# A change to a kernel

A Trainium2 kernel in Tile for eight cores. Each change is traced through the code before it is run; then its result is given, and at the end why.

## The inputs

From the reference program:

~~~python
kernel_name = 'mk_adaln_d1_jaxref_r8_5d3679'
~~~

The reference program's inputs, by name, type and shape, before any split over the cores:

~~~text
L0_attn_x: bfloat16 [4, 1024, 256]
L0_attn_ln1_w: bfloat16 [256]
L0_attn_in_proj_w: bfloat16 [4256, 256]
L0_attn_conv_w: bfloat16 [2176, 1, 4]
L0_attn_conv_b: bfloat16 [2176]
L0_attn_A_log: bfloat16 [32]
L0_attn_D_param: bfloat16 [32]
L0_attn_dt_bias: bfloat16 [32]
L0_attn_mnorm_w: bfloat16 [2048]
L0_attn_out_proj_w: bfloat16 [256, 2048]
L0_attn_ln2_w: bfloat16 [256]
L0_attn_mlp_in_w: bfloat16 [2048, 256]
L0_attn_mlp_out_w: bfloat16 [256, 1024]
L0_ffn_weight: bfloat16 [256, 256]
L0_ffn_rram_variation: bfloat16 [256, 256]
L0_c: bfloat16 [4, 256]
L0_wmod: bfloat16 [256, 1536]
~~~

## The kernel

This version passes the check below. Parts that the changes do not touch are left out, as marked.

~~~python
import functools
from concourse import mybir
import concourse.bass as bass
from concourse.libnrt import (
    PhysicalAddress,
    get_dma_mask_from_physical,
    logical_to_physical_core_id,
    TRN2_NUM_CORES_PER_NODE,
)
from concourse.kernels.custom_comms.operand import DstId, remote_transfer
BF = mybir.dt.bfloat16
F32 = mybir.dt.float32
F16 = mybir.dt.float16
ALU = mybir.AluOpType
AF = mybir.ActivationFunctionType
AX = mybir.AxisListType
def input_shard_spec():
    ab = ("core_a", "core_b")
    return {
        "L0_attn_x": (ab, None, None),
        "L0_c": (ab, None),
        "L0_attn_A_log": ("hbm",),
        "L0_attn_D_param": ("hbm",),
        "L0_attn_dt_bias": ("hbm",),
        "L0_attn_mnorm_w": ("hbm",),
        "L0_attn_out_proj_w": (None, "hbm"),
    }
@functools.cache
def _phys(slot):
    return [
        logical_to_physical_core_id(lg, slot, trn_type="TRN2")
        for lg in range(TRN2_NUM_CORES_PER_NODE)
    ]
def _route(arm, rank_to):
    ph = _phys(arm.node_id_4 & 1)
    lg = ph.index(arm.pa.phys)
    dst = ph[lg - lg % 8 + rank_to]
    pa = PhysicalAddress.from_phys(dst)
    return DstId(rid=pa.rid, pnc=pa.pnc), get_dma_mask_from_physical(arm.pa.phys, dst)
def _mask_to(arm, rank_from, rank_to):
    ph = _phys(arm.node_id_4 & 1)
    lg = ph.index(arm.pa.phys)
    base = lg - lg % 8
    return get_dma_mask_from_physical(ph[base + rank_from], ph[base + rank_to])
def _rank(arm):
    ph = _phys(arm.node_id_4 & 1)
    return ph.index(arm.pa.phys) % 8
def kernel(tc, ins, outs):
    nc = tc.nc
    V, S, G, T = nc.vector, nc.scalar, nc.gpsimd, nc.tensor
# ... lines 51 to 54 left out
    ENG = mybir.EngineType
    es = ExitStack()
    with es:
        es.enter_context(tc.manual_schedule(engines={ENG.PE, ENG.Activation, ENG.DVE, ENG.Pool, ENG.SP}))
        P = es.enter_context(tc.sbuf_pool(name="const", bufs=1))
        W1 = es.enter_context(tc.sbuf_pool(name="w1", bufs=1))
        W2 = es.enter_context(tc.sbuf_pool(name="w2", bufs=2))
        W3 = es.enter_context(tc.sbuf_pool(name="w3", bufs=3))
        W4 = es.enter_context(tc.sbuf_pool(name="w4", bufs=3))
        XSP = es.enter_context(tc.sbuf_pool(name="xs", bufs=1))
        PG = es.enter_context(tc.psum_pool(name="pg", bufs=2))
        PX = es.enter_context(tc.psum_pool(name="px", bufs=3))
        PY = es.enter_context(tc.psum_pool(name="py", bufs=2))
        PD = es.enter_context(tc.psum_pool(name="pd", bufs=1))
        def pg(name="pg", dt=F32, n=512):
            return PG.tile([128, n], dt, name=name, tag="pg")
        BLK = [(0, 512), (512, 256), (768, 256)]
        NB = len(BLK)
        x = i_["x"]
        xT = XSP.tile([128, 2, 1024], BF, name="xT", tag="XS2")
        ipw = i_["in_proj_w"]
        wx = P.tile([128, 2, 1024], BF, name="wx")
        wz = P.tile([128, 2, 1024], BF, name="wz")
        wbc = P.tile([128, 2, 128], BF, name="wbc")
        wdt = P.tile([128, 2, 16], BF, name="wdt")
        wmod = XSP.tile([128, 2, 1536], BF, name="wmod", tag="XS3")
        wmv = i_["wmod"][:, :].rearrange("(k p) n -> p k n", p=128)
        hv = P.tile([16, 2], BF, name="hv")
        cw = P.tile([128, 9, 4], BF, name="cw")
        cb = P.tile([128, 9], BF, name="cb")
        cwd, cbd = i_["conv_w"], i_["conv_b"]
        wo = P.tile([128, 8, 256], BF, name="wo")
        wmi = P.tile([128, 2, 2048], BF, name="wmi")
        wmo = P.tile([128, 8, 256], BF, name="wmo")
        wf = W1.tile([128, 2, 256], BF, name="wf")
        wr = W1.tile([128, 2, 256], BF, name="wr")
        xown = [P.tile([128, 2, n // 2], BF, name="xown%d" % i) for i, (_, n) in enumerate(BLK)]
        hown = [P.tile([128, 2, n // 2], BF, name="hown%d" % i) for i, (_, n) in enumerate(BLK)]
        def vecload(name, src, cols, eng):
            t = P.tile([128, cols], BF, name=name)
            eng.dma_start(out=t[:], in_=src.rearrange("(k p) -> p k", p=128))
            return t
# ... lines 97 to 103 left out
        nc.scalar.dma_start(out=cw[:, 8, :], in_=cwd[2048:2176, :, :].rearrange("p o t -> p (o t)"))
        nc.scalar.dma_start(out=cb[:, 8:9], in_=cbd[2048:2176].unsqueeze(1))
        nc.sync.dma_start_transpose(out=wx[:], in_=ipw[bass.ds(q * 1024 + 2048, 1024), :])
        nc.sync.dma_start(out=hv[:, 0:1], in_=i_["A_log"][:].unsqueeze(1))
        nc.sync.dma_start(out=hv[:, 1:2], in_=i_["dt_bias"][:].unsqueeze(1))
        nc.sync.dma_start(
            out=cw[:, 0:8, :],
# ... lines 111 to 119 left out
        onesm = P.tile([128, 128], BF, name="onesm")
        V.memset(onesm[:], 1.0 / 256.0)
        epsc = P.tile([128, 2], F32, name="epsc")
        V.memset(epsc[:, 0:1], 1e-5)
        V.memset(epsc[:, 1:2], 1e-19)
        ident = P.tile([128, 128], BF, name="ident")
# ... lines 126 to 130 left out
        ones1 = P.tile([128, 128], BF, name="ones1")
        V.memset(ones1[:], 1.0)
        caus = P.tile([128, 64], F32, name="caus")
# ... lines 134 to 139 left out
        rmask = P.tile([128, 8, 64], BF, name="rmask")
        G.memset(rmask[:], 1.0)
        G.memset(rmask[:, :, 0:1], 0.0)
        KL8 = P.tile([128, 8, 192], F16, name="KL8")
        MV8 = P.tile([128, 8, 16, 64], F16, name="MV8")
        KL = [KL8[:, 4 * g : 4 * g + 4, :] for g in range(2)]
        MV = [MV8[:, 4 * g : 4 * g + 4, :, :] for g in range(2)]
        mk = P.tile([128, 64], F16, name="mk")
        mt = P.tile([128, 64], F16, name="mt")
        G.memset(mk[96:128, :], -20000.0)
        G.affine_select(out=mk[96:128, :], in_=mk[96:128, :], pattern=[[1, 64]], compare_op=ALU.is_ge,
                        fill=0.0, base=-2, channel_multiplier=-2)
        G.memset(mt[96:128, :], 1.0)
        G.affine_select(out=mt[96:128, :], in_=mt[96:128, :], pattern=[[1, 64]], compare_op=ALU.is_ge,
                        fill=0.0, base=0, channel_multiplier=-2)
        G.affine_select(out=mt[96:128, :], in_=mt[96:128, :], pattern=[[-1, 64]], compare_op=ALU.is_ge,
                        fill=0.0, base=1, channel_multiplier=2)
# ... lines 157 to 161 left out
        mhi = P.tile([128, 1], F32, name="mhi")
        mlo = P.tile([128, 1], F32, name="mlo")
        selr = P.tile([128, 16], F16, name="selr")
        idv = ident[:].rearrange("p (g e h) -> p g e h", e=2, h=16)
        V.tensor_reduce(out=mhi[:], in_=idv[:, :, 0, :], axis=AX.XY, op=ALU.add)
        V.tensor_reduce(out=mlo[:], in_=idv[:, :, 1, :], axis=AX.XY, op=ALU.add)
# ... lines 168 to 179 left out
        xn = P.tile([128, 2, 1024], BF, name="xn")
        xTs = P.tile([128, 2, 4, 8, 2, 64], BF, name="xTs")
        BT = P.tile([128, 1024], BF, name="BT")
        GC = P.tile([128, 2, 1024], BF, name="GC")
        sz = P.tile([128, 8, 1024], BF, name="sz")
        mod = P.tile([128, 12], F32, name="mod")
        ca1 = P.tile([128, 2], F32, name="ca1")
        sc = P.tile([128, 2], BF, name="sc")
        cf = P.tile([128, 2], F32, name="cf")
        def modcols(j0, j1):
            mp = pg("mp")
            for j in range(j0, j1):
                for kt in range(2):
                    T.matmul(
                        mp[:, j : j + 1], lhsT=wmod[:, kt, 128 * j : 128 * j + 128],
                        rhs=sc[:, kt : kt + 1], start=(kt == 0), stop=(kt == 1),
                    )
            V.tensor_copy(out=mod[:, j0:j1], in_=mp[:, j0:j1])
        def f32vec(name, src, cols):
            t = P.tile([128, cols], F32, name=name)
            V.tensor_copy(out=t[:], in_=src)
            return t
        def rsqrt(out, src, scale):
            lv = W1.tile([128, src.shape[-1]], F32, name="lv", tag="lv")
            S.activation(out=lv[:], in_=src, func=AF.Ln, bias=epsc[:, 0:1], scale=scale)
            S.activation(out=out, in_=lv[:], func=AF.Exp, scale=-0.5)
        nrm = [{}, {}]
        def n1(b):
            d = nrm[b]
            tk = slice(512 * b, 512 * b + 512)
            mean = pg("mean")
            for kt in range(2):
                T.matmul(mean[:], lhsT=onesm[:], rhs=xT[:, kt, tk], start=(kt == 0), stop=(kt == 1))
            d["xc"] = xc = W2.tile([128, 2, 512], BF, name="xc", tag="dty")
            d["sq"] = sq = W1.tile([128, 2, 512], BF, name="sq", tag="s%d" % b)
            for kt in range(2):
                V.tensor_tensor(out=xc[:, kt, :], in0=xT[:, kt, tk], in1=mean[:], op=ALU.subtract)
                S.activation(out=sq[:, kt, :], in_=xc[:, kt, :], func=AF.Square)
        def n2(b):
            d = nrm[b]
            xc, sq = d["xc"], d["sq"]
            var = pg("var")
            for kt in range(2):
                T.matmul(var[:], lhsT=onesm[:], rhs=sq[:, kt, :], start=(kt == 0), stop=(kt == 1))
            rs = W2.tile([128, 512], BF, name="rs")
            rsqrt(rs[:], var[:], 1.0)
            V.tensor_tensor(out=xc[:], in0=xc[:], in1=rs[:].unsqueeze(1).to_broadcast([128, 2, 512]), op=ALU.mult)
        def n3(b):
            d = nrm[b]
            xc = d["xc"]
            d["sq2"] = sq2 = W1.tile([128, 2, 512], BF, name="sq2", tag="s%d" % (2 + b))
            d["hT"] = hT = W1.tile([128, 2, 512], BF, name="hT", tag="s%d" % (4 + b))
            for kt in range(2):
                V.tensor_scalar(
                    out=hT[:, kt, :], in0=xc[:, kt, :], scalar1=ca1[:, kt : kt + 1],
                    scalar2=mod[:, kt : kt + 1], op0=ALU.mult, op1=ALU.add,
                )
                S.activation(out=sq2[:, kt, :], in_=hT[:, kt, :], func=AF.Square)
        def n4(b):
# ... lines 239 to 244 left out
            rs2 = W2.tile([128, 512], BF, name="rs2", tag="rs")
# ... lines 246 to 252 left out
        V.tensor_scalar(out=cf[:], in0=c_sb[:], scalar1=-1.0, scalar2=80.0, op0=ALU.mult, op1=ALU.min)
        S.activation(out=cf[:], in_=cf[:], func=AF.Exp)
        n1(0)
        n1(1)
        V.tensor_scalar(out=cf[:], in0=cf[:], scalar1=1.0, scalar2=None, op0=ALU.add)
        V.reciprocal(out=cf[:], in_=cf[:])
        V.tensor_tensor(out=sc[:], in0=cf[:], in1=c_sb[:], op=ALU.mult)
        modcols(0, 4)
        V.tensor_scalar(out=ca1[:], in0=mod[:, 2:4], scalar1=1.0, scalar2=None, op0=ALU.add)
# ... lines 262 to 264 left out
        for w in (wbc, wdt):
            for kt in range(2):
                V.tensor_scalar(out=w[:, kt, :], in0=w[:, kt, :], scalar1=ln1f[:, kt : kt + 1], scalar2=None, op0=ALU.mult)
        wdt8 = P.tile([128, 2, 8, 16], BF, name="wdt8")
        V.tensor_copy(out=wdt8[:], in_=wdt[:].unsqueeze(2).to_broadcast([128, 2, 8, 16]))
        wB2 = P.tile([128, 2, 2, 64], BF, name="wB2")
        wC2 = P.tile([128, 2, 2, 64], BF, name="wC2")
        V.tensor_copy(out=wB2[:], in_=wbc[:, :, 0:64].unsqueeze(2).to_broadcast([128, 2, 2, 64]))
        V.tensor_copy(out=wC2[:], in_=wbc[:, :, 64:128].unsqueeze(2).to_broadcast([128, 2, 2, 64]))
        halo = P.tile([128, 10, 3], BF, name="halo")
        dW = P.tile([128, 10, 4, 128], BF, name="dW", tag="big")
        dup = P.tile([128, 2, 2, 64], BF, name="dup")
        sel16 = P.tile([16, 8, 16], BF, name="sel16")
        cvec = P.tile([128, 5], BF, name="cvec")
        bcf = P.tile([128, 12], F32, name="bcf")
        Alog, dtb = bcf[:, 10:11], bcf[:, 11:12]
        V.tensor_copy(out=dup[:, 0, :, :], in_=ident[:, 0:64].unsqueeze(1).to_broadcast([128, 2, 64]))
        V.tensor_copy(out=dup[:, 1, :, :], in_=ident[:, 64:128].unsqueeze(1).to_broadcast([128, 2, 64]))
        V.tensor_copy(out=sel16[:], in_=ident[0:16, 0:16].unsqueeze(1).to_broadcast([16, 8, 16]))
        V.tensor_copy(out=cvec[:, 0:4], in_=cw[:, 8, :])
        V.tensor_copy(out=cvec[:, 4:5], in_=cb[:, 8:9])
        vp = pg("vp")
        for i in range(2):
            T.matmul(vp[:, 5 * i : 5 * i + 5], lhsT=dup[:, i, :, :].rearrange("p a b -> p (a b)"), rhs=cvec[:], start=True, stop=True)
        T.matmul(vp[:, 10:12], lhsT=sel16[:].rearrange("p a b -> p (a b)"), rhs=hv[:], start=True, stop=True)
        V.tensor_copy(out=bcf[:], in_=vp[:, 0:12])
        cwf = f32vec("cwf", cw[:].rearrange("p a b -> p (a b)"), 36)
        cbf = f32vec("cbf", cb[:, 0:8], 8)
        def conv_w(k, t):
            return bcf[:, 5 * (k - 8) + t : 5 * (k - 8) + t + 1] if k >= 8 else cwf[:, 4 * k + t : 4 * k + t + 1]
        def conv_b(k):
            return bcf[:, 5 * (k - 8) + 4 : 5 * (k - 8) + 5] if k >= 8 else cbf[:, k : k + 1]
        def diag(k, eng=None):
            for t in range(4):
                (eng or V).tensor_scalar(out=dW[:, k, t, :], in0=ident[:], scalar1=conv_w(k, t), scalar2=None, op0=ALU.mult)
        diag(8)
        n4(0)
# ... lines 302 to 305 left out
        Dv = P.tile([128, 8], BF, name="Dv")
        for e in range(2):
            nc.sync.dma_start(
                out=Dv[64 * e : 64 * e + 64, :],
                in_=i_["D_param"][:].rearrange("(k e) -> e k", e=2)[e : e + 1, :].to_broadcast([64, 8]),
            )
        nc.sync.dma_start(out=wmod[:, :, 512:1536], in_=wmv[:, :, 512:1536])
# ... lines 313 to 319 left out
        negA = P.tile([128, 1], F32, name="negA")
        cvn = [0]
        def cvt():
            cvn[0] += 1
            k = cvn[0] % 6
            if k < 3:
                return PX.tile([128, 512], F32, name="cv", tag="dps")
            if k < 5:
                return PY.tile([128, 512], F32, name="cv", tag="yp")
            return PD.tile([128, 512], F32, name="cv", tag="sp")
        def proj(lhs, tk, name):
            p = pg(name)
            for kt in range(2):
                T.matmul(p[:], lhsT=lhs(kt), rhs=xn[:, kt, tk], start=(kt == 0), stop=(kt == 1))
            return p
        def pre(k, b):
            tk = slice(512 * b, 512 * b + 512)
            if k < 8:
                p = proj(lambda kt: wx[:, kt, 128 * k : 128 * k + 128], tk, "pX")
            else:
                w = wB2 if k == 8 else wC2
                p = proj(lambda kt: w[:, kt, :, :].rearrange("p a b -> p (a b)"), tk, "pB")
            U = W4.tile([128, 515], BF, name="U", tag="U")
            if b == 0:
                V.memset(U[:, 0:3], 0.0)
            else:
                V.tensor_copy(out=U[:, 0:3], in_=halo[:, k, :])
            V.tensor_copy(out=U[:, 3:515], in_=p[:])
# ... lines 348 to 350 left out
        def conv(k, b, U):
            p = cvt()
            for t in range(4):
                T.matmul(p[:], lhsT=dW[:, k, t, :], rhs=U[:, t : t + 512], start=(t == 0), stop=(t == 3))
            tk = slice(512 * b, 512 * b + 512)
            if k < 8:
                S.activation(
                    out=xTs[:, b, k % 4, :, k // 4, :], in_=p[:].rearrange("p (c s) -> p c s", s=64),
                    func=AF.Silu, bias=conv_b(k),
                )
            elif k == 8:
                S.activation(out=BT[:, tk], in_=p[:], func=AF.Silu, bias=conv_b(8))
            else:
                S.activation(out=GC[64:128, 0, tk], in_=p[64:128, :], func=AF.Silu, bias=conv_b(9)[64:128, :])
                S.activation(out=GC[0:64, 1, tk], in_=p[0:64, :], func=AF.Silu, bias=conv_b(9)[0:64, :])
        def zpart(b, k):
            tk = slice(512 * b, 512 * b + 512)
            p = proj(lambda kt: wz[:, kt, 128 * k : 128 * k + 128], tk, "pZ")
            S.activation(out=sz[:, k, tk], in_=p[:], func=AF.Silu)
        XS = [None, None]
        def xtrans(b):
            XS[b] = [
                XSP.tile([128, 4, 8, 128], BF, name="XS%d" % (2 * b + a), tag="XS%d" % (2 * b + a)) for a in range(2)
            ]
            for a in range(2):
                nc.sync.dma_start_transpose(
                    out=XS[b][a][:].rearrange("p k c f -> p (k c) f"),
                    in_=xTs[:, b, :, :, :, :].rearrange("p k c a s -> p (k c a s)"),
                )
        dts = [{}, {}]
        def dt1(b):
            d = dts[b]
            tk = slice(512 * b, 512 * b + 512)
            dp = pg("dp")
            for kt in range(2):
                T.matmul(dp[:], lhsT=wdt8[:, kt, :, :].rearrange("p a b -> p (a b)"), rhs=xn[:, kt, tk], start=(kt == 0), stop=(kt == 1))
            d["y"] = y = W2.tile([128, 512], F32, name="dty", tag="dty")
            ay = W1.tile([128, 512], F32, name="day", tag="s%d" % b)
            S.activation(out=y[:], in_=dp[:], func=AF.Relu, bias=dtb)
            S.activation(out=ay[:], in_=dp[:], func=AF.Abs, bias=dtb)
            S.activation(out=ay[:], in_=ay[:], func=AF.Exp, scale=-1.0)
            S.activation(out=ay[:], in_=ay[:], func=AF.Ln, bias=1.0)
            G.tensor_tensor(out=y[:], in0=y[:], in1=ay[:], op=ALU.add)
            d["da"] = da = W1.tile([128, 512], F32, name="dda", tag="s%d" % (4 + b))
            G.tensor_scalar(out=da[:], in0=y[:], scalar1=negA[:], scalar2=-80.0, op0=ALU.mult, op1=ALU.max)
        def dt2(b):
            d = dts[b]
            y = d["y"]
            S.activation(out=y[32:64, :], in_=y[32:64, :], func=AF.Ln, bias=epsc[32:64, 1:2])
        def dt3(b):
            d = dts[b]
            y, da = d["y"], d["da"]
            cum = W1.tile([128, 512], F32, name="cum", tag="s%d" % (2 + b))
            V.tensor_tensor_scan(cum[:], rmask[:].rearrange("p a b -> p (a b)"), da[:], 0.0, op0=ALU.mult, op1=ALU.add)
            G.tensor_scalar(out=y[0:32, :], in0=cum[0:32, :], scalar1=-1.0, scalar2=None, op0=ALU.mult)
            G.tensor_copy(out=y[64:96, :], in_=cum[64:96, :])
            hi = W2.tile([128, 512], F16, name="hi", tag="aX")
            G.tensor_copy(out=hi[0:96, :], in_=y[0:96, :])
            G.tensor_tensor(out=y[0:96, :], in0=y[0:96, :], in1=hi[0:96, :], op=ALU.subtract)
            G.tensor_scalar(out=y[0:96, :], in0=y[0:96, :], scalar1=mlo[0:96, :], scalar2=None, op0=ALU.mult)
            vt = P.tile([128, 512], F16, name="val%d" % b)
            d["v"] = vt
            d["hi"] = hi
        def dt4(b):
            d = dts[b]
            vt, hi, y = d["v"], d["hi"], d["y"]
            V.scalar_tensor_tensor(out=vt[0:96, :], in0=hi[0:96, :], scalar=mhi[0:96, :], in1=y[0:96, :], op0=ALU.mult, op1=ALU.add)
        def fill(g, n=1):
            vt = dts[g // 2]["v"]
            g2 = 4 * (g % 2)
            sl = slice(64 * g2, 64 * g2 + 256 * n)
            G.tensor_copy(out=KL8[0:64, g2 : g2 + 4 * n, 64:128], in_=vt[0:64, sl].rearrange("p (c s) -> p c s", s=64))
            for h in range(16):
                nc.sync.dma_start(
                    out=MV8[64 + h : 96 : 16, g2 : g2 + 4 * n, h, :],
                    in_=vt[64 + h : 96 : 16, sl].rearrange("p (c s) -> p c s", s=64),
                )
        Btok = P.tile([128, 16, 64], BF, name="Btok")
        def gpart(b):
            gps = pg("gps")
            bps = PG.tile([128, 8, 64], BF, name="bps", tag="pg")
            for c8 in range(8):
                c = 8 * b + c8
                ck = slice(64 * c, 64 * c + 64)
                for hf in range(2):
                    T.matmul(
                        gps[64 * hf : 64 * hf + 64, 64 * c8 : 64 * c8 + 64], lhsT=BT[0:64, ck], rhs=GC[0:64, 1, ck],
                        start=True, stop=True, skip_group_check=True,
                    )
            for c8 in range(8):
# ... lines 441 to 446 left out
            for hf in range(2):
                rows = slice(64 * hf, 64 * hf + 64)
                V.tensor_tensor(
                    out=GC[rows, hf, tk].rearrange("p (c s) -> p c s", s=64),
                    in0=gps[rows, :].rearrange("p (c s) -> p c s", s=64),
                    in1=caus[rows, :].unsqueeze(1).to_broadcast([64, 8, 64]), op=ALU.mult,
                )
        Dvf = P.tile([128, 8], F32, name="Dvf")
        dD = P.tile([128, 8, 128], BF, name="dD")
        ln2f = P.tile([128, 2], F32, name="ln2f")
        mnf = P.tile([128, 8], F32, name="mnf")
        cb1 = P.tile([128, 2], F32, name="cb1")
        ga = P.tile([128, 2], F32, name="ga")
        gt = P.tile([128, 2], F32, name="gt")
        scb = P.tile([128, 2, 128], BF, name="scb")
        gbr = P.tile([128, 256], F32, name="gbr")
        wfin = P.tile([128, 2, 256], BF, name="wfin")
        def guard(out, src, tmp):
            V.tensor_scalar(out=tmp, in0=src, scalar1=0.0, scalar2=2.0, op0=ALU.is_ge, op1=ALU.mult)
            V.scalar_tensor_tensor(out=out, in0=src, scalar=-1.0, in1=src, op0=ALU.mult, op1=ALU.max)
            V.tensor_scalar(out=out, in0=out, scalar1=0.25, scalar2=None, op0=ALU.max)
            V.scalar_tensor_tensor(out=out, in0=tmp, scalar=-1.0, in1=out, op0=ALU.add, op1=ALU.mult)
        def late(i):
            if i == 0:
# ... lines 471 to 473 left out
                for k in range(4):
                    V.tensor_scalar(out=dD[:, k, :], in0=ident[:], scalar1=Dvf[:, k : k + 1], scalar2=None, op0=ALU.mult)
            elif i == 1:
                for k in range(4, 8):
                    V.tensor_scalar(out=dD[:, k, :], in0=ident[:], scalar1=Dvf[:, k : k + 1], scalar2=None, op0=ALU.mult)
            elif i == 3:
                modcols(4, 12)
                V.tensor_scalar(out=cb1[:], in0=mod[:, 8:10], scalar1=1.0, scalar2=None, op0=ALU.add)
                guard(ga[:], mod[:, 4:6], gt[:])
                V.tensor_copy(out=scb[:], in_=sc[:].unsqueeze(2).to_broadcast([128, 2, 128]))
            elif i == 4:
# ... lines 485 to 487 left out
                gbt = W1.tile([128, 256], F32, name="gbt", tag="s0")
                gbs = W1.tile([128, 256], F32, name="gbs", tag="s1")
# ... lines 490 to 497 left out
            elif i == 7:
                V.tensor_scalar(out=wmi[:, 0, :], in0=wmi[:, 0, :], scalar1=ln2f[:, 0:1], scalar2=None, op0=ALU.mult)
            elif i == 8:
                V.tensor_scalar(out=wmi[:, 1, :], in0=wmi[:, 1, :], scalar1=ln2f[:, 1:2], scalar2=None, op0=ALU.mult)
        def late_ffn():
            wq = W1.tile([128, 2, 256], F32, name="wq", tag="s4")
            wq2 = W1.tile([128, 2, 256], F32, name="wq2", tag="s5")
            G.tensor_scalar(out=wq[:], in0=wf[:], scalar1=0.2, scalar2=0.6, op0=ALU.is_gt, op1=ALU.mult)
            G.tensor_scalar(out=wq2[:], in0=wf[:], scalar1=-0.2, scalar2=-0.6, op0=ALU.is_lt, op1=ALU.mult)
            G.tensor_tensor(out=wq[:], in0=wq[:], in1=wq2[:], op=ALU.add)
            G.tensor_tensor(out=wq[:], in0=wq[:], in1=wr[:], op=ALU.add)
            return wq
        S.activation(out=negA[:], in_=Alog, func=AF.Exp)
        G.tensor_scalar(out=negA[:], in0=negA[:], scalar1=-1.0, scalar2=None, op0=ALU.mult)
        dt1(0)
        dt1(1)
# ... lines 514 to 516 left out
        order = [8, 9, 0, 4, 1, 5, 2, 6, 3, 7]
        prev = None
        for kt in range(2):
            V.tensor_scalar(out=wx[:, kt, :], in0=wx[:, kt, :], scalar1=ln1f[:, kt : kt + 1], scalar2=None, op0=ALU.mult)
        for i, k in enumerate(order):
            cur = (k, 0, pre(k, 0))
# ... lines 523 to 536 left out
        for kt in range(2):
            V.tensor_scalar(out=wz[:, kt, :], in0=wz[:, kt, :], scalar1=ln1f[:, kt : kt + 1], scalar2=None, op0=ALU.mult)
        prev = None
        for i, k in enumerate(order):
            cur = (k, 1, pre(k, 1))
# ... lines 542 to 553 left out
        V.scalar_tensor_tensor(
            out=wfin[:], in0=wq[:], scalar=-0.5, in1=gbr[:].unsqueeze(1).to_broadcast([128, 2, 256]),
            op0=ALU.mult, op1=ALU.mult,
        )
        gpart(1)
        for k in range(8):
            zpart(1, k)
        hFs = [P.tile([128, 512], F32, name="hF%d" % i) for i in range(2)]
        hG = P.tile([128, 512], F32, name="hG")
        front = {}
        def f_decay(c):
            kl, mv = KL[c // 4 % 2], MV[c // 4 % 2]
            E = W1.tile([128, 2, 512], BF, name="E", tag="s%d" % (c % 3))
            aS = W3.tile([128, 8], F32, name="aS", tag="aS")
            dN = W3.tile([128, 8], F32, name="dN", tag="dN")
            for a in range(2):
                dps = PX.tile([128, 512], F32, name="dps", tag="dps")
                lh = kl[:, c % 4, 64:192] if a == 0 else kl[:, c % 4, 0:128]
                T.matmul(
                    dps[:], lhsT=lh, rhs=mv[:, c % 4, 8 * a : 8 * a + 8, :].rearrange("p a b -> p (a b)"),
                    start=True, stop=True,
                )
                S.activation(out=E[:, a, :], in_=dps[:], func=AF.Exp)
                d63 = dps[:].rearrange("p (j t) -> p j t", t=64)
                so = 64 * a
                S.activation(out=aS[so : so + 64, :], in_=d63[so : so + 64, :, 63], func=AF.Exp)
                so = 64 - so
                S.activation(out=dN[so : so + 64, :], in_=d63[so : so + 64, :, 63], func=AF.Exp)
            front[c] = {"E": E, "aS": aS, "dN": dN}
        def f_mask(c):
            d = front[c]
            ck = slice(64 * c, 64 * c + 64)
            d["M"] = M = W1.tile([128, 2, 8, 64], BF, name="M", tag="s%d" % (3 + c % 2))
            V.tensor_tensor(
                out=M[:], in0=d["E"][:].rearrange("p a (j t) -> p a j t", t=64),
                in1=GC[:, :, ck].unsqueeze(2).to_broadcast([128, 2, 8, 64]), op=ALU.mult,
            )
        def f_scale(c):
            d = front[c]
            if c < 15:
                b, c8 = divmod(c, 8)
                d["aX"] = aX = W2.tile([128, 8, 64], BF, name="aX", tag="aX")
                G.tensor_tensor(
                    out=aX[:].rearrange("p (k e) f -> p k e f", e=2),
                    in0=XS[b][0][:, :, c8, :].rearrange("p k (e f) -> p k e f", e=2),
                    in1=d["aS"][:].rearrange("p (k e) -> p k e", e=2).unsqueeze(3).to_broadcast([128, 4, 2, 64]), op=ALU.mult,
                )
        def chunk_back(c):
            b, c8 = divmod(c, 8)
            d = front.pop(c)
            M, dN = d["M"], d["dN"]
            ck = slice(64 * c, 64 * c + 64)
            if c < 15:
                aX = d["aX"]
                sp = PD.tile([128, 512], F32, name="sp", tag="sp")
                T.matmul(sp[64:128, :], lhsT=Btok[0:64, c, :], rhs=aX[0:64, :, :].rearrange("p a b -> p (a b)"), start=True, stop=True)
                T.matmul(sp[0:64, :], lhsT=Btok[64:128, c, :], rhs=aX[64:128, :, :].rearrange("p a b -> p (a b)"), start=True, stop=True)
                hF = hFs[c % 2]
                if c > 0:
                    G.tensor_tensor(
                        out=hG[:].rearrange("p (j f) -> p j f", f=64), in0=hFs[1 - c % 2][:].rearrange("p (j f) -> p j f", f=64),
                        in1=dN[:].unsqueeze(2).to_broadcast([128, 8, 64]), op=ALU.mult,
                    )
                f_scale(c + 1)
                if c > 0:
                    V.tensor_tensor(out=hF[:], in0=hG[:], in1=sp[:], op=ALU.add)
                else:
                    V.tensor_copy(out=hF[:], in_=sp[:])
                nb, n8 = divmod(c + 1, 8)
                hv4 = hF[:].rearrange("p (k f) -> p k f", f=128)
                V.tensor_copy(out=XS[nb][0][64:128, :, n8, :], in_=hv4[64:128])
                S.activation(out=XS[nb][1][0:64, :, n8, :], in_=hv4[0:64], func=AF.Copy)
            yp = PY.tile([128, 8, 64], F32, name="yp", tag="yp")
            for k in range(8):
                T.matmul(yp[:, k, :], lhsT=dD[:, k, :], rhs=xTs[:, b, k % 4, c8, k // 4, :], start=(k == 0), stop=False, skip_group_check=True)
            for k in range(8):
                a, jj = divmod(k, 4)
                for e in range(2):
                    j = 2 * jj + e
                    T.matmul(
                        yp[64 * e : 64 * e + 64, k, :], lhsT=XS[b][a][:, jj, c8, 64 * e : 64 * e + 64], rhs=M[:, a, j, :],
                        start=False, stop=True, skip_group_check=True,
                    )
            d["yp"] = yp
            return yp
        gd = P.tile([64, 1024], BF, name="gd")
        def chunk_out(c, yp):
            b, c8 = divmod(c, 8)
            ck = slice(64 * c, 64 * c + 64)
            V.tensor_tensor(out=sz[:, :, ck], in0=yp[:], in1=sz[:, :, ck], op=ALU.mult)
        def chunk_sq(c):
            ck = slice(64 * c, 64 * c + 64)
            p = pg("gram")
            for k in range(8):
                T.matmul(p[0:64, 0:64], lhsT=sz[:, k, ck], rhs=sz[:, k, ck], start=(k == 0), stop=(k == 7))
            V.tensor_tensor(out=gd[:, ck], in0=p[0:64, 0:64], in1=ident[0:64, 0:64], op=ALU.mult)
        st = [P.tile([128, 2, 3, n // 2], BF, name="st%d" % i) for i, (_, n) in enumerate(BLK)]
        rv = [P.tile([128, 3, n // 2], BF, name="rv%d" % i) for i, (_, n) in enumerate(BLK)]
        own = [P.tile([128, 3, n // 2], BF, name="own%d" % i) for i, (_, n) in enumerate(BLK)]
        fin = [P.tile([128, n // 256, 256], BF, name="fin%d" % i) for i, (_, n) in enumerate(BLK)]
        gat = [nc.dram_tensor("gat%d" % i, [8, n // 256, 128, 256], BF) for i, (_, n) in enumerate(BLK)]
        def out_o(i, o):
            t0, n = BLK[i]
            p = pg("po")
            for k in range(8):
                T.matmul(p[:, 0:n], lhsT=wo[:, k, 128 * o : 128 * o + 128], rhs=sz[:, k, t0 : t0 + n], start=(k == 0), stop=(k == 7))
            S.activation(out=st[i][:, :, o, :], in_=p[:, 0:n].rearrange("p (u t) -> p u t", u=2), func=AF.Copy)
        def out_ss(i):
            t0, n = BLK[i]
            p = pg("pss")
            T.matmul(p[:, 0:n], lhsT=ones1[0:64, :], rhs=gd[:, t0 : t0 + n], start=True, stop=True)
            V.tensor_copy(out=st[i][:, :, 2, :], in_=p[:, 0:n].rearrange("p (u t) -> p u t", u=2))
        def exchange(i):
            sem = coll.sems[i]
            for arm in tc.SwitchCoreId([ENG.Pool], n=512):
                r = _rank(arm)
                dst, mask = _route(arm, r ^ 1)
                coll.remote_dma_fused(
                    [remote_transfer(dst_ids=[dst], dma_engine_mask=mask, remote_sem=sem.sem,
                                     src=st[i][:, 1 - r % 2, :, :], dst=rv[i][:])]
                )
                coll.wait_inc(sem, bin(_mask_to(arm, r ^ 1, r)).count("1"), acquire=[rv[i][:]])
            nc.sync.dma_start(out=own[i][:], in_=st[i][:, bass.ds(q, 1), :, :].squeeze(1))
        def mm2(p, lhs, rhs, n):
            for kt in range(n):
                T.matmul(p, lhsT=lhs(kt), rhs=rhs(kt), start=(kt == 0), stop=(kt == n - 1))
        def alloc(i):
            flat = XSP.tile([128, 4096], BF, name="pb%d" % i, tag="XS%d" % (1 - i % 2))
            known = {}
            pos = [0]
            def get(name, dt, *shape):
                if i % 2 == 0 and name in ("hg", "ao", "lt", "rsm"):
                    return W1.tile([128, *shape], dt, name=name, tag=name)
                if name not in known:
                    n = 1
                    for k in shape:
                        n *= k
                    n *= 2 if dt == F32 else 1
                    known[name] = flat[:, pos[0] : pos[0] + n]
                    pos[0] += n
                    assert pos[0] <= 4096
                v = known[name]
                v = v.bitcast(F32) if dt == F32 else v
                return v.rearrange("p (a b) -> p a b", a=shape[0]) if len(shape) == 2 else v
            return get
        def post(i):
            m = BLK[i][1] // 2
            al = alloc(i)
            LNE = "natural_log_exp_and_others"
            tot = al("tot", BF, 3, m)
            V.tensor_tensor(out=tot[:], in0=own[i][:], in1=rv[i][:], op=ALU.add)
            rsm = al("rsm", BF, m)
            rsqrt(rsm[:], tot[:, 2, :], 1.0 / 2048.0)
            yield
            xr = al("xr", BF, 2, m)
            V.tensor_tensor(out=xr[:], in0=tot[:, 0:2, :], in1=rsm[:].unsqueeze(1).to_broadcast([128, 2, m]), op=ALU.mult)
            V.tensor_tensor(out=xr[:], in0=xr[:], in1=hown[i][:], op=ALU.add)
            sq = al("sqp", BF, 2, m)
            S.activation(out=sq[:], in_=xr[:], func=AF.Square)
            yield
            p = pg("pv")
            mm2(p[:, 0:m], lambda k: onesm[:], lambda k: sq[:, k, :], 2)
            rsx = al("rsm", BF, m)
            rsqrt(rsx[:], p[:, 0:m], 1.0)
            yield
            xn2 = al("xn2", BF, 2, m)
            V.tensor_tensor(out=xn2[:], in0=xr[:], in1=rsx[:].unsqueeze(1).to_broadcast([128, 2, m]), op=ALU.mult)
            yield
            hg = al("hg", BF, 8, m)
            S.preload_act_table_set("silu_and_others")
            w = 512 // m
            for k0 in range(0, 8, w):
                p1 = pg("pgate")
                p2 = PX.tile([128, 512], F32, name="pup", tag="dps")
# ... lines 728 to 733 left out
                sg = W2.tile([128, 512], BF, name="sg", tag="sg")
# ... lines 735 to 744 left out
            for o in range(2):
                V.scalar_tensor_tensor(
                    out=x1[:, o, :], in0=ao[:, o, :], scalar=ga[:, o : o + 1], in1=xown[i][:, o, :],
                    op0=ALU.mult, op1=ALU.add,
                )
            yield
            p = pg("pmean")
            mm2(p[:, 0:m], lambda k: onesm[:], lambda k: x1[:, k, :], 2)
            xc = al("xc2", BF, 2, m)
            V.tensor_tensor(out=xc[:], in0=x1[:], in1=p[:, 0:m].unsqueeze(1).to_broadcast([128, 2, m]), op=ALU.subtract)
            sq = al("sqp", BF, 2, m)
            S.activation(out=sq[:], in_=xc[:], func=AF.Square)
            yield
            p = pg("pvar")
            mm2(p[:, 0:m], lambda k: onesm[:], lambda k: sq[:, k, :], 2)
            rsl = al("rsm", BF, m)
            rsqrt(rsl[:], p[:, 0:m], 1.0)
            yield
            V.tensor_tensor(out=xc[:], in0=xc[:], in1=rsl[:].unsqueeze(1).to_broadcast([128, 2, m]), op=ALU.mult)
            h2 = al("h2", BF, 2, m)
            for kt in range(2):
                V.tensor_scalar(
                    out=h2[:, kt, :], in0=xc[:, kt, :], scalar1=cb1[:, kt : kt + 1],
                    scalar2=mod[:, 6 + kt : 7 + kt], op0=ALU.mult, op1=ALU.add,
                )
            lt = al("lt", BF, 2, m)
            V.tensor_scalar(out=lt[:], in0=h2[:], scalar1=-0.33, scalar2=None, op0=ALU.is_lt)
            V.tensor_scalar(out=h2[:], in0=h2[:], scalar1=0.33, scalar2=None, op0=ALU.is_gt)
            V.tensor_tensor(out=lt[:], in0=lt[:], in1=h2[:], op=ALU.subtract)
            yield
            p = pg("pf")
            nt = m // 128
            for tt in range(nt):
                o = p[:, 256 * tt : 256 * tt + 256]
                for kt in range(2):
                    T.matmul(o[:, 128 * kt : 128 * kt + 128], lhsT=x1[:, kt, 128 * tt : 128 * tt + 128], rhs=ident[:], start=(tt == 0 and kt == 0), stop=False, skip_group_check=True)
                for kt in range(2):
                    T.matmul(o, lhsT=lt[:, kt, 128 * tt : 128 * tt + 128], rhs=wfin[:, kt, :], start=False, stop=(kt == 1), skip_group_check=True)
            V.tensor_copy(out=fin[i][:], in_=p[:, 0 : 256 * nt].rearrange("p (a b) -> p a b", a=nt))
        def gather(i):
            t0, n = BLK[i]
            nt = n // 256
            sem = coll.sems[NB + i]
            od = outs[0]
            for arm in tc.SwitchCoreId([ENG.Pool, ENG.SP], n=512):
                r = _rank(arm)
                if r:
                    dst, mask = _route(arm, 0)
                    for tt in range(nt):
                        coll.remote_dma_fused(
                            [remote_transfer(dst_ids=[dst], dma_engine_mask=mask, remote_sem=sem.sem,
                                             src=fin[i][:, tt, :], dst=gat[i][r, tt, :, :])]
                        )
                    continue
                cnt = nt * sum(bin(_mask_to(arm, k, 0)).count("1") for k in range(1, 8))
                coll.wait_inc(sem, cnt, acquire=[gat[i][:, :, :, :]])
                nc.sync.dma_start(
                    out=od[0, t0 : t0 + n // 2, :].rearrange("(t p) d -> p t d", p=128), in_=fin[i][:]
                )
                nc.sync.dma_start(
                    out=od[0, t0 + n // 2 : t0 + n, :], in_=gat[i][1, :, :, :].rearrange("t p d -> (t p) d")
                )
                nc.sync.dma_start(
                    out=od[1:4, t0 : t0 + n, :],
                    in_=gat[i][2:8, :, :, :].rearrange("(b u) t p d -> b (u t p) d", u=2),
                )
        S.preload_act_table_set("natural_log_exp_and_others")
        f_decay(0)
        f_mask(0)
        f_scale(0)
        for a, rows in ((0, slice(64, 128)), (1, slice(0, 64))):
            V.memset(XS[0][a][rows, :, 0, :], 0.0)
        f_decay(1)
        coll = es.enter_context(
            tc.collective(
                replica_groups=[list(range(8))],
# ... lines 821 to 823 left out
        gens = {}
        def step(i):
            if i not in gens:
                gens[i] = post(i)
            next(gens[i], None)
        def mid(c):
            if c >= 10:
                step(0)
            if c >= 14:
                step(1)
        def after(c):
            if c == 3:
                fill(2)
            elif c == 7:
                fill(3)
                out_o(0, 0)
            elif c == 8:
                out_ss(0)
                out_o(0, 1)
            elif c == 9:
                exchange(0)
            elif c == 11:
                out_o(1, 0)
            elif c == 12:
                out_ss(1)
                out_o(1, 1)
                step(0)
            elif c == 13:
                exchange(1)
            elif c == 15:
                chunk_sq(15)
                step(1)
            if c >= 10 and c != 12:
                step(0)
        for c in range(16):
            if c + 2 < 16:
                f_decay(c + 2)
            yp = chunk_back(c)
            mid(c)
# ... lines 863 to 866 left out
            chunk_out(c, yp)
            after(c)
        out_ss(2)
        out_o(2, 0)
        out_o(2, 1)
        exchange(2)
        gather(0)
        for _ in range(7):
            step(1)
        gather(1)
        for _ in range(10):
            step(2)
        gather(2)
~~~

## The check

Each version is built for the chip and then run in the instruction-level simulator with its race detector on. The run must end, and the outputs must be finite and agree with the reference within bounds. A version can fail by a data race, a semaphore race, a deadlock, NaN or inf, wrong values, a read of memory that it has not written, or a refusal by the build. The simulator fills memory that was never written with NaN and refuses most reads of bytes that still belong to an earlier tile. Tile gives a tile its slot at its first write; tiles of one tag take their slots in the order in which the code first writes them, while other ready work may be reordered; a deadlock over slots is found when the kernel is built.

## Change 1, to the kernel above

~~~diff
--- before.py
+++ after.py
@@ -59,8 +59,7 @@
         P = es.enter_context(tc.sbuf_pool(name="const", bufs=1))
         W1 = es.enter_context(tc.sbuf_pool(name="w1", bufs=1))
         W2 = es.enter_context(tc.sbuf_pool(name="w2", bufs=2))
-        W3 = es.enter_context(tc.sbuf_pool(name="w3", bufs=3))
-        W4 = es.enter_context(tc.sbuf_pool(name="w4", bufs=3))
+        W4 = es.enter_context(tc.sbuf_pool(name="w4", bufs=5))
         XSP = es.enter_context(tc.sbuf_pool(name="xs", bufs=1))
         PG = es.enter_context(tc.psum_pool(name="pg", bufs=2))
         PX = es.enter_context(tc.psum_pool(name="px", bufs=3))
@@ -328,7 +327,7 @@
                 return PY.tile([128, 512], F32, name="cv", tag="yp")
             return PD.tile([128, 512], F32, name="cv", tag="sp")
         def proj(lhs, tk, name):
-            p = pg(name)
+            p = cvt() if name == "pZ" else pg(name)
             for kt in range(2):
                 T.matmul(p[:], lhsT=lhs(kt), rhs=xn[:, kt, tk], start=(kt == 0), stop=(kt == 1))
             return p
@@ -404,17 +403,18 @@
             V.tensor_tensor_scan(cum[:], rmask[:].rearrange("p a b -> p (a b)"), da[:], 0.0, op0=ALU.mult, op1=ALU.add)
             G.tensor_scalar(out=y[0:32, :], in0=cum[0:32, :], scalar1=-1.0, scalar2=None, op0=ALU.mult)
             G.tensor_copy(out=y[64:96, :], in_=cum[64:96, :])
-            hi = W2.tile([128, 512], F16, name="hi", tag="aX")
-            G.tensor_copy(out=hi[0:96, :], in_=y[0:96, :])
-            G.tensor_tensor(out=y[0:96, :], in0=y[0:96, :], in1=hi[0:96, :], op=ALU.subtract)
+            hi = W4.tile([128, 515], F16, name="hi", tag="U")
+            G.tensor_copy(out=hi[0:96, 0:512], in_=y[0:96, :])
+            G.tensor_tensor(out=y[0:96, :], in0=y[0:96, :], in1=hi[0:96, 0:512], op=ALU.subtract)
             G.tensor_scalar(out=y[0:96, :], in0=y[0:96, :], scalar1=mlo[0:96, :], scalar2=None, op0=ALU.mult)
             vt = P.tile([128, 512], F16, name="val%d" % b)
             d["v"] = vt
             d["hi"] = hi
+            del hi
         def dt4(b):
             d = dts[b]
             vt, hi, y = d["v"], d["hi"], d["y"]
-            V.scalar_tensor_tensor(out=vt[0:96, :], in0=hi[0:96, :], scalar=mhi[0:96, :], in1=y[0:96, :], op0=ALU.mult, op1=ALU.add)
+            V.scalar_tensor_tensor(out=vt[0:96, :], in0=hi[0:96, 0:512], scalar=mhi[0:96, :], in1=y[0:96, :], op0=ALU.mult, op1=ALU.add)
         def fill(g, n=1):
             vt = dts[g // 2]["v"]
             g2 = 4 * (g % 2)
@@ -561,11 +561,11 @@
         hFs = [P.tile([128, 512], F32, name="hF%d" % i) for i in range(2)]
         hG = P.tile([128, 512], F32, name="hG")
         front = {}
+        AHEAD = 4
+        HGV = (10, 11, 14, 15)
         def f_decay(c):
             kl, mv = KL[c // 4 % 2], MV[c // 4 % 2]
             E = W1.tile([128, 2, 512], BF, name="E", tag="s%d" % (c % 3))
-            aS = W3.tile([128, 8], F32, name="aS", tag="aS")
-            dN = W3.tile([128, 8], F32, name="dN", tag="dN")
             for a in range(2):
                 dps = PX.tile([128, 512], F32, name="dps", tag="dps")
                 lh = kl[:, c % 4, 64:192] if a == 0 else kl[:, c % 4, 0:128]
@@ -574,12 +574,20 @@
                     start=True, stop=True,
                 )
                 S.activation(out=E[:, a, :], in_=dps[:], func=AF.Exp)
-                d63 = dps[:].rearrange("p (j t) -> p j t", t=64)
-                so = 64 * a
-                S.activation(out=aS[so : so + 64, :], in_=d63[so : so + 64, :, 63], func=AF.Exp)
-                so = 64 - so
-                S.activation(out=dN[so : so + 64, :], in_=d63[so : so + 64, :, 63], func=AF.Exp)
-            front[c] = {"E": E, "aS": aS, "dN": dN}
+            front[c] = {"E": E}
+        aSs = P.tile([128, 16, 8], F32, name="aSs")
+        dNs = P.tile([128, 16, 8], F32, name="dNs")
+        aXs = {}
+        def f_small(g, n=1):
+            p = PX.tile([128, 2, 4 * n, 8], F32, name="small", tag="dps")
+            for a in range(2):
+                for c in range(4 * n):
+                    cc = 4 * (g % 2) + c
+                    lh = KL8[:, cc, 64:192] if a == 0 else KL8[:, cc, 0:128]
+                    T.matmul(p[:, a, c, :], lhsT=lh, rhs=MV8[:, cc, 8 * a : 8 * a + 8, 63], start=True, stop=True)
+            for a in range(2):
+                for t, so in ((aSs, 64 * a), (dNs, 64 - 64 * a)):
+                    S.activation(out=t[so : so + 64, 4 * g : 4 * g + 4 * n, :], in_=p[so : so + 64, a, :, :], func=AF.Exp)
         def f_mask(c):
             d = front[c]
             ck = slice(64 * c, 64 * c + 64)
@@ -589,39 +597,40 @@
                 in1=GC[:, :, ck].unsqueeze(2).to_broadcast([128, 2, 8, 64]), op=ALU.mult,
             )
         def f_scale(c):
-            d = front[c]
             if c < 15:
                 b, c8 = divmod(c, 8)
-                d["aX"] = aX = W2.tile([128, 8, 64], BF, name="aX", tag="aX")
+                aXs[c] = W4.tile([128, 515], BF, name="aX", tag="U")
+                aX = aXs[c][:, 0:512].rearrange("p (a b) -> p a b", b=64)
                 G.tensor_tensor(
-                    out=aX[:].rearrange("p (k e) f -> p k e f", e=2),
+                    out=aX.rearrange("p (k e) f -> p k e f", e=2),
                     in0=XS[b][0][:, :, c8, :].rearrange("p k (e f) -> p k e f", e=2),
-                    in1=d["aS"][:].rearrange("p (k e) -> p k e", e=2).unsqueeze(3).to_broadcast([128, 4, 2, 64]), op=ALU.mult,
+                    in1=aSs[:, c, :].rearrange("p (k e) -> p k e", e=2).unsqueeze(3).to_broadcast([128, 4, 2, 64]), op=ALU.mult,
                 )
         def chunk_back(c):
             b, c8 = divmod(c, 8)
             d = front.pop(c)
-            M, dN = d["M"], d["dN"]
+            M, dN = d["M"], dNs[:, c, :]
             ck = slice(64 * c, 64 * c + 64)
             if c < 15:
-                aX = d["aX"]
+                aXt = aXs.pop(c)
+                aX = aXt[:, 0:512].rearrange("p (a b) -> p a b", b=64)
                 sp = PD.tile([128, 512], F32, name="sp", tag="sp")
                 T.matmul(sp[64:128, :], lhsT=Btok[0:64, c, :], rhs=aX[0:64, :, :].rearrange("p a b -> p (a b)"), start=True, stop=True)
                 T.matmul(sp[0:64, :], lhsT=Btok[64:128, c, :], rhs=aX[64:128, :, :].rearrange("p a b -> p (a b)"), start=True, stop=True)
                 hF = hFs[c % 2]
                 if c > 0:
-                    G.tensor_tensor(
+                    (V if c in HGV else G).tensor_tensor(
                         out=hG[:].rearrange("p (j f) -> p j f", f=64), in0=hFs[1 - c % 2][:].rearrange("p (j f) -> p j f", f=64),
-                        in1=dN[:].unsqueeze(2).to_broadcast([128, 8, 64]), op=ALU.mult,
+                        in1=dN.unsqueeze(2).to_broadcast([128, 8, 64]), op=ALU.mult,
                     )
-                f_scale(c + 1)
+                f_scale(c + AHEAD)
                 if c > 0:
                     V.tensor_tensor(out=hF[:], in0=hG[:], in1=sp[:], op=ALU.add)
                 else:
                     V.tensor_copy(out=hF[:], in_=sp[:])
                 nb, n8 = divmod(c + 1, 8)
                 hv4 = hF[:].rearrange("p (k f) -> p k f", f=128)
-                V.tensor_copy(out=XS[nb][0][64:128, :, n8, :], in_=hv4[64:128])
+                S.activation(out=XS[nb][0][64:128, :, n8, :], in_=hv4[64:128], func=AF.Copy)
                 S.activation(out=XS[nb][1][0:64, :, n8, :], in_=hv4[0:64], func=AF.Copy)
             yp = PY.tile([128, 8, 64], F32, name="yp", tag="yp")
             for k in range(8):
@@ -652,12 +661,16 @@
         own = [P.tile([128, 3, n // 2], BF, name="own%d" % i) for i, (_, n) in enumerate(BLK)]
         fin = [P.tile([128, n // 256, 256], BF, name="fin%d" % i) for i, (_, n) in enumerate(BLK)]
         gat = [nc.dram_tensor("gat%d" % i, [8, n // 256, 128, 256], BF) for i, (_, n) in enumerate(BLK)]
-        def out_o(i, o):
+        pos = {}
+        def out_o(i, o, h=None):
             t0, n = BLK[i]
-            p = pg("po")
-            for k in range(8):
+            if h != 1:
+                pos[i, o] = pg("po")
+            p = pos[i, o]
+            for k in range(8) if h is None else range(4 * h, 4 * h + 4):
                 T.matmul(p[:, 0:n], lhsT=wo[:, k, 128 * o : 128 * o + 128], rhs=sz[:, k, t0 : t0 + n], start=(k == 0), stop=(k == 7))
-            S.activation(out=st[i][:, :, o, :], in_=p[:, 0:n].rearrange("p (u t) -> p u t", u=2), func=AF.Copy)
+            if h != 0:
+                S.activation(out=st[i][:, :, o, :], in_=p[:, 0:n].rearrange("p (u t) -> p u t", u=2), func=AF.Copy)
         def out_ss(i):
             t0, n = BLK[i]
             p = pg("pss")
@@ -809,9 +822,11 @@
                     in_=gat[i][2:8, :, :, :].rearrange("(b u) t p d -> b (u t p) d", u=2),
                 )
         S.preload_act_table_set("natural_log_exp_and_others")
+        f_small(0, 2)
         f_decay(0)
         f_mask(0)
-        f_scale(0)
+        for c in range(AHEAD):
+            f_scale(c)
         for a, rows in ((0, slice(64, 128)), (1, slice(0, 64))):
             V.memset(XS[0][a][rows, :, 0, :], 0.0)
         f_decay(1)
@@ -827,33 +842,32 @@
                 gens[i] = post(i)
             next(gens[i], None)
         def mid(c):
-            if c >= 10:
+            if c >= 11:
                 step(0)
-            if c >= 14:
-                step(1)
         def after(c):
-            if c == 3:
+            if c == 1:
                 fill(2)
-            elif c == 7:
+            elif c == 4:
+                f_small(2)
+            elif c == 5:
                 fill(3)
-                out_o(0, 0)
             elif c == 8:
+                f_small(3)
+                out_o(0, 0, 0)
+            elif c == 9:
+                out_o(0, 0, 1)
                 out_ss(0)
                 out_o(0, 1)
-            elif c == 9:
                 exchange(0)
-            elif c == 11:
+            elif c == 12:
                 out_o(1, 0)
-            elif c == 12:
+            elif c == 13:
                 out_ss(1)
                 out_o(1, 1)
-                step(0)
-            elif c == 13:
                 exchange(1)
             elif c == 15:
                 chunk_sq(15)
-                step(1)
-            if c >= 10 and c != 12:
+            if c >= 11 and c not in (12, 13):
                 step(0)
         for c in range(16):
             if c + 2 < 16:
@@ -870,10 +884,12 @@
         out_o(2, 0)
         out_o(2, 1)
         exchange(2)
+        for _ in range(12):
+            step(0)
         gather(0)
-        for _ in range(7):
+        for _ in range(12):
             step(1)
         gather(1)
-        for _ in range(10):
+        for _ in range(12):
             step(2)
         gather(2)
~~~

### Trace

1. Hunks in diff order.
 - Pools: W3 goes (tags aS, dN); W4 has `bufs=5` (tag U).
 - `proj`: "pZ" now uses `cvt()` (PSUM tags dps, yp, sp).
 - `dt3`/`dt4`: `hi` moves to W4 tag U, `[128, 515]` F16, columns 0:512 used.
 - `f_decay` loses the aS and dN activations; new const tiles `aSs`, `dNs` `[128, 16, 8]`, new `f_small`, `AHEAD = 4`, `HGV`.
 - `f_scale`: aX in tag U, held in `aXs`, scalar from `aSs[:, c, :]`.
 - `chunk_back`: `dNs[:, c, :]`, `f_scale(c + AHEAD)`, hG on V for three chunks, state copy to XS[nb][0] on ScalarE.
 - `out_o`: optional halves, with `pos` holding the pg tile.
 - Prologue: `f_small(0, 2)`, four `f_scale` calls.
 - `mid`/`after`: fills, out_ss, out_o and steps move, and f_small is added. Tail: step counts of 12.

2. W4: can five slots hold tag U? In `chunk_back(c)` the two matmuls reading aX(c) are traced before `f_scale(c + 4)` first writes aX(c+4). Live tiles are c, c+1, c+2, c+3, and then c+4: five at most, and the new write needs only an older slot, aX(c-1), whose readers precede it. U and hi tiles have their last readers in conv and `dt4`, before the chunk loop. F16 and BF are both 2 bytes, so 515 elements take 1030 bytes in either case. No wait runs backwards here.

3. pZ through `cvt()`: each result is a 512-column F32 tile, one bank, read by one Silu activation before its slot is needed again. The tags dps (3), yp (2) and sp (1) are used in order. The activation in `zpart` is traced right after its matmuls, so a one-slot sp is simply waited for.

4. `f_small` operands. `PX.tile([128, 2, 4 * n, 8], F32)` with n=2 is 2·8·8·4 = 512 bytes, within a 2 KiB bank. lhsT is 128 columns of F16 and rhs is 8 columns with step 64, as legal as the operands in `f_decay`. Every matmul has `start=True`; the Trainium skill states that this clears bits and not data, so the 16 column groups of 8 keep their values. For a=0, aSs takes rows 0:64 and dNs rows 64:128; for a=1 the reverse. All 128 rows of both are written, for chunks `4 * g : 4 * g + 4 * n`.

5. Do the moved fills overwrite KL8 or MV8 still to be read? `fill(2)` at after(1) replaces slots 0..3, read by `f_decay(0)` to `f_decay(3)`. Decays 0 and 1 precede the loop, decay 2 is traced at c=0 and decay 3 at c=1. `f_small(0, 2)` precedes the loop as well. `fill(3)` at after(5) replaces slots 4..7; `f_decay(7)` is traced at c=5 ahead of it. `f_decay(8)` comes at c=6, after `fill(2)`. Tracked WAR and RAW edges give the right contents.

6. Who writes `aSs[:, c, :]` before `f_scale(c)` reads it? The writers are:
 - `f_small(0, 2)`: indices 0..7, in the prologue.
 - `f_small(2)` in after(4): indices 8..11.
 - `f_small(3)` in after(8): indices 12..15.
 The readers are `f_scale(0..3)` in the prologue, then `f_scale(c + AHEAD)` inside `chunk_back(c)`. At c=0 it reads index 4; at c=3 it reads index 7; both lie in the first write. At c=4, `chunk_back(4)` calls `f_scale(8)`, which reads `aSs[:, 8, :]`.

7. The loop body is `f_decay(c + 2)`, `yp = chunk_back(c)`, `mid(c)`, four lines left out, `chunk_out(c, yp)`, `after(c)`. So at c=4 the read of index 8 is traced before `f_small(2)`, which sits in `after(4)` of the same trip. Could an unseen line fill it? `f_small` and `aSs` are new names and the left-out lines are unchanged, so they cannot write it. Could scheduling repair it? The later write of index 8 conflicts with the earlier read, so dependency tracking orders the write after it. The read therefore sees bytes of a const tile that nothing ever wrote.

8. The same happens at c=8: `f_scale(12)` reads `aSs[:, 12, :]` before `f_small(3)` in after(8). Indices 9..11 (at c=5..7) and 13, 14 (at c=9, 10) are written in time. With a lead of 4, each group's first chunk misses its write by one trip.

9. `dNs[:, c, :]` is read in `chunk_back(c)` itself: index 8 at c=8, after after(4); index 12 at c=12, after after(8). Those are written in time.

10. XS rows: `f_scale(c)` must read XS[b][0] before `chunk_back(c-1)` replaces rows 64:128 of chunk c; an earlier `f_scale` only helps. The chunk 0 memset still follows `f_scale(0)`. The ScalarE copy from hF rows 64:128 to the same rows is legal.

11. `out_o(0, 0, 0)` at after(8) keeps a pg tile open until after(9). PG has two slots, so a single gram can use the other; the lines placing `chunk_sq` are partly left out. Block 0 covers chunks 0..7, whose sz is final by c=7. The inner `pos = [0]` in `alloc` is local and does not touch the dict.

12. exchange(0) at after(9) follows out_ss(0) and both out_o halves; exchange(1) at after(13) follows chunks 8..11. Extra `step` calls hit `next(gens[i], None)` and do nothing once the generator is spent.

13. Weighing: the read of `aSs[:, 8, :]` on GpSimd at c=4 is certain on every schedule and is met before the second one at c=8. It should stop the run as a read of memory never written; were that not caught, the NaN fill would pass through aX into the state and the outputs. The forecast is a never-written read.

Verdict before the run: it reads memory that it has not written, or goes out of bounds (chance of passing: 3 in 100).

### Result

The version read memory that it had not written, or went out of bounds.

~~~text
concourse.bass_interp.WorkerFailure: Worker process crashed during simulation: 1 (exit code 1), 2 (exit code 1), 3 (exit code 1), 4 (exit code 1), 5 (exit code 1), 6 (exit code 1), 7 (exit code 1), 8 (exit code 1)
Worker 1 raised RuntimeError: Attempt to read data for sbuf tensor aSs_942 (id: 136) accessed memory that's uninitialized
(The other workers' errors are in this exception's `raised`, and on stderr.)
~~~

## Trying a fix

Steps 6 to 8 found this fault: `aSs_942` in the message is the tile `aSs`, unwritten at index 8 and later at 12. The message gives no index. A repair must place each `f_small` one trip earlier; moving the calls keeps `AHEAD = 4`.

~~~diff
--- before.py
+++ after.py
@@ -848,10 +848,11 @@
             if c == 1:
                 fill(2)
-            elif c == 4:
+            elif c == 3:
                 f_small(2)
             elif c == 5:
                 fill(3)
+            elif c == 7:
+                f_small(3)
             elif c == 8:
-                f_small(3)
                 out_o(0, 0, 0)
             elif c == 9:
~~~

`f_small(2)` in `after(3)` now precedes `f_scale(8)` at c=4, and `f_small(3)` in `after(7)` precedes `f_scale(12)` at c=8. Their operands come from `fill(2)` at c=1 and `fill(3)` at c=5, so both are present. The tag dps still gets one short-lived tile per call. The remaining risk is a later fault in the rearranged tail or in the `out_o` halves, which the early stop hid; the printed order shows none. Chance of passing: 87 in 100.

The patched version passed the check.

The run confirms that both late writes now precede their reads; the patched version was not run on a chip. The patch cures the fault and keeps the lead of four; no part of the change is given up. "A repair must place each `f_small` one trip earlier" is too wide: `f_small(0, 2)` stays in the prologue, and by the code `AHEAD = 3` would also do. The two moves were not tested apart.

## Why change 1 failed

The rule is the checker's, from the code order and the message: for a read such as this `tensor_tensor`'s, bytes must be written before they are read. Before the change, `f_decay(c)` wrote a fresh `aS` per chunk, ahead of `f_scale(c)`.

A chip would be harmed (not run): by the code, aX(8) would be scaled by leftover SBUF bytes and feed the carried state.

The trace in hindsight. The forecast was right. Step 7 decided it, by placing `chunk_back(4)` before `after(4)` in one trip and testing both an unseen writer and a reordering.

The end of step 8 is inexact. It says that each group's first chunk misses its write by one trip, but the read and the write stand in the same trip, as step 7 says, and only the groups that begin at 8 and 12 miss. Steps 6, 7 and 9 hold.

Step 2 rests on left-out lines for where conv and `dt4` are called, and step 11 for where `chunk_sq` stands.

The patched version also settles the doubts closed in steps 2 to 5 and 9 to 12, as far as the simulator goes. It keeps `AHEAD = 4`, so step 2's five live aX tiles ran in the five slots of W4.

To carry over. When a change reads values a fixed number of trips ahead and produces them in groups inside the same loop, compare for each group's first index the trip and the place in the body of its read with those of its write.
